# Completion tracking and pacing of the indirect embedding-row gathers in a raw Bass DLRM tower kernel

A Trainium2 kernel in raw Bass, reviewed for correctness before it was run.

## The reference

~~~python
import numpy as np
import jax
import jax.numpy as jnp
def _softmax(x, axis=-1):
    return jax.nn.softmax(x, axis=axis)
def _gelu(x):
    return jax.nn.gelu(x, approximate=True)
def _silu(x):
    return jax.nn.silu(x)
def _sigmoid(x):
    return jax.nn.sigmoid(x)
def _layernorm(x, axis=-1, eps=1e-05):
    m = jnp.mean(x, axis=axis, keepdims=True)
    v = jnp.var(x, axis=axis, keepdims=True)
    return (x - m) / jnp.sqrt(v + eps)
def _scatter_add(tgt, idx, src, axis=0):
    return tgt.at[idx].add(src)
def _segment_sum(src, seg, n):
    return jax.ops.segment_sum(src, seg, n)
kernel_name = 'mk_dlrm_tower_d1_rec_r8_24e716'
def setup_inputs(seed: int=0):
    np.random.seed(seed)
    _w = jnp.asarray
    def _rec_inputs():
        import jax
        import jax.numpy as jnp
        _tk = jax.random.key(seed)
        ids = jnp.stack([jax.random.randint(jax.random.fold_in(_tk, 200 + f), (512,), 0, v, jnp.int32) for f, v in enumerate([12500, 1250, 1250, 1000, 12500, 125000, 1250, 12500, 1250, 1000, 1000, 1250, 12500, 12500, 1250, 1000, 1000, 1000, 1250, 12500, 1250, 1000, 12500, 12500, 1000, 1000])], axis=1)
        tbl_0 = 0.05 * jax.random.normal(jax.random.fold_in(_tk, 500 + 0), (12500, 128), jnp.float32)
        tbl_1 = 0.05 * jax.random.normal(jax.random.fold_in(_tk, 500 + 1), (1250, 128), jnp.float32)
        tbl_2 = 0.05 * jax.random.normal(jax.random.fold_in(_tk, 500 + 2), (1250, 128), jnp.float32)
        tbl_3 = 0.05 * jax.random.normal(jax.random.fold_in(_tk, 500 + 3), (1000, 128), jnp.float32)
        tbl_4 = 0.05 * jax.random.normal(jax.random.fold_in(_tk, 500 + 4), (12500, 128), jnp.float32)
        tbl_5 = 0.05 * jax.random.normal(jax.random.fold_in(_tk, 500 + 5), (125000, 128), jnp.float32)
        tbl_6 = 0.05 * jax.random.normal(jax.random.fold_in(_tk, 500 + 6), (1250, 128), jnp.float32)
        tbl_7 = 0.05 * jax.random.normal(jax.random.fold_in(_tk, 500 + 7), (12500, 128), jnp.float32)
        tbl_8 = 0.05 * jax.random.normal(jax.random.fold_in(_tk, 500 + 8), (1250, 128), jnp.float32)
        tbl_9 = 0.05 * jax.random.normal(jax.random.fold_in(_tk, 500 + 9), (1000, 128), jnp.float32)
        tbl_10 = 0.05 * jax.random.normal(jax.random.fold_in(_tk, 500 + 10), (1000, 128), jnp.float32)
        tbl_11 = 0.05 * jax.random.normal(jax.random.fold_in(_tk, 500 + 11), (1250, 128), jnp.float32)
        tbl_12 = 0.05 * jax.random.normal(jax.random.fold_in(_tk, 500 + 12), (12500, 128), jnp.float32)
        tbl_13 = 0.05 * jax.random.normal(jax.random.fold_in(_tk, 500 + 13), (12500, 128), jnp.float32)
        tbl_14 = 0.05 * jax.random.normal(jax.random.fold_in(_tk, 500 + 14), (1250, 128), jnp.float32)
        tbl_15 = 0.05 * jax.random.normal(jax.random.fold_in(_tk, 500 + 15), (1000, 128), jnp.float32)
        tbl_16 = 0.05 * jax.random.normal(jax.random.fold_in(_tk, 500 + 16), (1000, 128), jnp.float32)
        tbl_17 = 0.05 * jax.random.normal(jax.random.fold_in(_tk, 500 + 17), (1000, 128), jnp.float32)
        tbl_18 = 0.05 * jax.random.normal(jax.random.fold_in(_tk, 500 + 18), (1250, 128), jnp.float32)
        tbl_19 = 0.05 * jax.random.normal(jax.random.fold_in(_tk, 500 + 19), (12500, 128), jnp.float32)
        tbl_20 = 0.05 * jax.random.normal(jax.random.fold_in(_tk, 500 + 20), (1250, 128), jnp.float32)
        tbl_21 = 0.05 * jax.random.normal(jax.random.fold_in(_tk, 500 + 21), (1000, 128), jnp.float32)
        tbl_22 = 0.05 * jax.random.normal(jax.random.fold_in(_tk, 500 + 22), (12500, 128), jnp.float32)
        tbl_23 = 0.05 * jax.random.normal(jax.random.fold_in(_tk, 500 + 23), (12500, 128), jnp.float32)
        tbl_24 = 0.05 * jax.random.normal(jax.random.fold_in(_tk, 500 + 24), (1000, 128), jnp.float32)
        tbl_25 = 0.05 * jax.random.normal(jax.random.fold_in(_tk, 500 + 25), (1000, 128), jnp.float32)
        _rk = jax.random.fold_in(_tk, 7)
        r_dense_features = -0.000520686 + 1.00062 * jax.random.normal(jax.random.fold_in(_rk, 101), (512, 128), jnp.float32)
        W_top1 = 0.0405887 * jax.random.normal(jax.random.fold_in(_tk, 801), (607, 512), jnp.float32)
        W_top2 = 0.0441942 * jax.random.normal(jax.random.fold_in(_tk, 802), (512, 256), jnp.float32)
        W_top3 = 0.0625 * jax.random.normal(jax.random.fold_in(_tk, 803), (256, 1), jnp.float32)
        b_top1 = jnp.zeros((512,), jnp.float32)
        b_top2 = jnp.zeros((256,), jnp.float32)
        return (r_dense_features, ids, tbl_0, tbl_1, tbl_2, tbl_3, tbl_4, tbl_5, tbl_6, tbl_7, tbl_8, tbl_9, tbl_10, tbl_11, tbl_12, tbl_13, tbl_14, tbl_15, tbl_16, tbl_17, tbl_18, tbl_19, tbl_20, tbl_21, tbl_22, tbl_23, tbl_24, tbl_25, W_top1, b_top1, W_top2, b_top2, W_top3)
    r_dense_features, ids, tbl_0, tbl_1, tbl_2, tbl_3, tbl_4, tbl_5, tbl_6, tbl_7, tbl_8, tbl_9, tbl_10, tbl_11, tbl_12, tbl_13, tbl_14, tbl_15, tbl_16, tbl_17, tbl_18, tbl_19, tbl_20, tbl_21, tbl_22, tbl_23, tbl_24, tbl_25, W_top1, b_top1, W_top2, b_top2, W_top3 = _rec_inputs()
    def _L0_rec_setup():
        import jax, jax.numpy as jnp
        import numpy as np
        NUM_SPARSE = 26
        EMBED_DIM = 128
        BATCH = 2048
        key = jax.random.key(seed)
        k1, k2 = jax.random.split(key)
        dense_features = jax.random.normal(k1, (BATCH, EMBED_DIM), dtype=jnp.float32)
        sparse_features = jax.random.normal(k2, (BATCH, NUM_SPARSE, EMBED_DIM), dtype=jnp.float32)
        return {'dense_features': dense_features, 'sparse_features': sparse_features}
    _L0_rec_all = _L0_rec_setup()
    _L0_rec_in = {k: v for k, v in _L0_rec_all.items() if k in ()}
    del _L0_rec_all
    return {'r_dense_features': r_dense_features, 'ids': ids, 'tbl_0': tbl_0, 'tbl_1': tbl_1, 'tbl_2': tbl_2, 'tbl_3': tbl_3, 'tbl_4': tbl_4, 'tbl_5': tbl_5, 'tbl_6': tbl_6, 'tbl_7': tbl_7, 'tbl_8': tbl_8, 'tbl_9': tbl_9, 'tbl_10': tbl_10, 'tbl_11': tbl_11, 'tbl_12': tbl_12, 'tbl_13': tbl_13, 'tbl_14': tbl_14, 'tbl_15': tbl_15, 'tbl_16': tbl_16, 'tbl_17': tbl_17, 'tbl_18': tbl_18, 'tbl_19': tbl_19, 'tbl_20': tbl_20, 'tbl_21': tbl_21, 'tbl_22': tbl_22, 'tbl_23': tbl_23, 'tbl_24': tbl_24, 'tbl_25': tbl_25, 'W_top1': W_top1, 'b_top1': b_top1, 'W_top2': W_top2, 'b_top2': b_top2, 'W_top3': W_top3}
def reference(r_dense_features, ids, tbl_0, tbl_1, tbl_2, tbl_3, tbl_4, tbl_5, tbl_6, tbl_7, tbl_8, tbl_9, tbl_10, tbl_11, tbl_12, tbl_13, tbl_14, tbl_15, tbl_16, tbl_17, tbl_18, tbl_19, tbl_20, tbl_21, tbl_22, tbl_23, tbl_24, tbl_25, W_top1, b_top1, W_top2, b_top2, W_top3):
    import jax
    import jax.numpy as jnp
    def _L0_rec_ref(dense_features, sparse_features):
        import jax, jax.numpy as jnp
        import numpy as np
        NUM_SPARSE = 26
        EMBED_DIM = 128
        BATCH = 2048
        F = NUM_SPARSE + 1
        combined = jnp.concatenate([dense_features[:, None, :], sparse_features], axis=1)
        interactions = jnp.einsum('bfd,bgd->bfg', combined, combined)
        iu, ju = jnp.triu_indices(F, k=1)
        interactions_flat = interactions[:, iu, ju]
        return jnp.concatenate([dense_features, interactions_flat], axis=1)
    e = jnp.stack([tbl_0[ids[:, 0]], tbl_1[ids[:, 1]], tbl_2[ids[:, 2]], tbl_3[ids[:, 3]], tbl_4[ids[:, 4]], tbl_5[ids[:, 5]], tbl_6[ids[:, 6]], tbl_7[ids[:, 7]], tbl_8[ids[:, 8]], tbl_9[ids[:, 9]], tbl_10[ids[:, 10]], tbl_11[ids[:, 11]], tbl_12[ids[:, 12]], tbl_13[ids[:, 13]], tbl_14[ids[:, 14]], tbl_15[ids[:, 15]], tbl_16[ids[:, 16]], tbl_17[ids[:, 17]], tbl_18[ids[:, 18]], tbl_19[ids[:, 19]], tbl_20[ids[:, 20]], tbl_21[ids[:, 21]], tbl_22[ids[:, 22]], tbl_23[ids[:, 23]], tbl_24[ids[:, 24]], tbl_25[ids[:, 25]]], axis=1)
    z = _L0_rec_ref(r_dense_features, e)
    z = z.reshape(z.shape[0], -1)
    h = jnp.concatenate([z, r_dense_features], axis=1)
    h = jnp.maximum(h @ W_top1 + b_top1, 0.0)
    h = jnp.maximum(h @ W_top2 + b_top2, 0.0)
    y = h @ W_top3
    return y
_drawn_inputs = setup_inputs
def setup_inputs(seed=0):
    import zlib
    import numpy as np
    out = dict(_drawn_inputs(seed))
    spreads = {'b_top1': (0.0, 0.1), 'b_top2': (0.0, 0.1)}
    factors = {}
    for name, (base, spread) in spreads.items():
        noise = np.random.default_rng([zlib.crc32(name.encode()), seed]).standard_normal(out[name].shape)
        drawn = base * np.exp(spread * noise) if base else spread * noise
        out[name] = jnp.asarray(drawn.astype(out[name].dtype))
    for name, factor in factors.items():
        out[name] = (out[name] * factor).astype(out[name].dtype)
    return out
~~~

## The kernel before

This version passed the check below.

~~~python
from contextlib import ExitStack
import concourse.bass as bass
from concourse import mybir
F32 = mybir.dt.float32
F32R = mybir.dt.float32r
I32 = mybir.dt.int32
ALU = mybir.AluOpType
ACT = mybir.ActivationFunctionType
P = 128
SLOTS = 32
ONEHOT = [4, 10, 11, 16, 17, 18, 22, 25, 26]
GROUPS = [[(0, 4)], [(12, 4)], [(5, 4)], [(9, 1), (19, 3)], [(23, 2)]]
def features(group):
    return [f + k for f, n in group for k in range(n)]
ORDER = [
    "h h g0:0 h g1:0 h g2:0 h g3:0 h g4:0 h h h",
    "u0:0 g0:1 u1:0 g1-4:1 u0-1:1",
    "g0-1:2 x0 l0-1:0 g2:2 l2-3:0 g3:2 e0 g4:2 y0",
    "u0:2 x1 l0:1 u1:2 l1-3:1 g0:3 e1 g1:3 y1",
    "x2 l0-1:2 g2:3 l2-3:2 g3-4:3 u0:3 x3 u1:3 e2 l0-1:3 y2 l2-3:3 e3 y3",
]
def plan_steps():
    kinds = {"h": "hot", "g": "group", "u": "gram", "l": "l1", "e": "end", "y": "y", "x": "x"}
    steps, hots = [], 0
    for word in " ".join(ORDER).split():
        kind, what = word[0], word[1:]
        if kind == "h":
            steps.append(("hot", 0, hots))
            hots += 1
        elif kind in "xey":
            steps.append((kinds[kind], int(what)))
        else:
            what, _, tile = what.partition(":")
            first, _, last = what.partition("-")
            for n in range(int(first), int(last or first) + 1):
                steps.append((kinds[kind], int(tile), n))
    return steps
def dlrm_tower(nc, dense, ids, tables, w1, b1, w2, b2, w3, out):
    B, D = dense.shape
    NF = len(tables) + 1
    N1, N2 = w2.shape
    T = B // P
    NCOL = NF - 1
    NQ = (NCOL + 3) // 4
    GB = 4
    UG = 16
    GT = 2
    UB = GB * UG
    NU = P // UB
    GC = GT * NCOL
    BK = 512
    BG = UG // 2
    NG4 = P // GB
    assert BG * GC <= BK and B == BK
    NH = len(ONEHOT)
    R8 = 8
    RP = tables[ONEHOT[0] - 1].shape[0] // R8
    NG = len(GROUPS)
    NPAIR = NF * (NF - 1) // 2
    ND = 2
    ACT_CHUNKS = (3, 6)
    DVE_CHUNKS = tuple(c for c in range(R8) if c not in ACT_CHUNKS)
    OHB = 10
    RAW = 2
    SPLIT = 2
    gathered = [f for g in GROUPS for f in features(g) if f]
    assert D == P and N1 == BK and sorted(gathered + ONEHOT) == list(range(1, NF))
    assert all(tables[f - 1].shape[0] == R8 * RP for f in ONEHOT) and w1.shape[0] == 2 * D + NPAIR
    steps = plan_steps()
    banked = [s for s in steps if s[0] in ("hot", "group")]
    def bank_of(s):
        return banked.index(s) % 2
    def stored_by_act(s):
        return s[0] == "hot" or s[2] in ((1, 3, 4) if s[1] == 0 else (0, 2, 4))
    def stored_count(s):
        return sum(stored_by_act(b) == stored_by_act(s) for b in banked[:banked.index(s) + 1])
    def pair_row(i):
        return D + i * NF - i * (i + 1) // 2
    NB = N1 // P
    SPREAD = RP // 16 * 16
    KF = 4
    FOLDED_ONES = 3 * P // 4 + NF - 1 - 4 * KF
    ONES_AT = 32 * (NCOL % 4)
    def depth(k):
        return ONES_AT + 1 if k == NQ - 1 else P
    def folds():
        for r in range(4):
            at = P // 4 * r
            k, top = KF, 4 * KF + 1
            if r == 0:
                yield k, k + 1, at + top, NF - top, KF - 1, at
                yield k + 1, k + 2, at + top + 4, NF - top - 4, KF - 2, at
            else:
                yield k, k + 2, at + top, NF - top, KF - 2, at
            if 4 * (KF + 2) + r < NCOL:
                yield k + 2, k + 3, at + top + 8, NF - top - 8, KF - 3, at
    def fold_to(i):
        for k0, k1, src, _, to, at in folds():
            if k0 <= i // 4 < k1 and src // 32 == i % 4:
                return to + i // 4 - k0, at + 32 * (i % 4) + i + 1 - src
    assert all(m <= 4 * (to + k - k0) + at // 32 + 1 for k0, k1, _, m, to, at in folds() for k in range(k0, k1))
    PACKS = len(list(folds())) + 1
    def act_stores(q):
        return q >= 2
    with ExitStack() as ctx:
        def sb(name, shape, dt=F32):
            return ctx.enter_context(nc.sbuf_tensor(name, shape, dt))
        def sem(name):
            return ctx.enter_context(nc.semaphore(name))
        ids_i = sb("ids_i", [P, T, NF - 1], I32)
        ids_f = sb("ids_f", [P, T, NF - 1])
        ids_t = sb("ids_t", [NF - 1, B], F32R)
        x_rows = sb("x_rows", [P, T, D])
        rows = sb("rows", [P, T, len(gathered), D])
        emb_t = sb("emb_t", [P, T, P, SLOTS])
        x_t = sb("x_t", [P, T, P])
        z = sb("z", [P, 2, NQ, P])
        w_pair = sb("w_pair", [P, NQ, N1])
        w_fold = sb("w_fold", [P, KF, N1])
        w_x = sb("w_x", [P, N1])
        w_2 = sb("w_2", [P, N1 // P, N2])
        w_3 = sb("w_3", [P, N2 // P])
        b_2 = sb("b_2", [P, N2 // P])
        zeros = sb("zeros", [P, 1])
        ident = sb("ident", [P, P])
        ident_r = sb("ident_r", [NF - 1, NF - 1], F32R)
        row_i = sb("row_i", [P, R8], I32)
        row_no = sb("row_no", [P, R8])
        neg_row = sb("neg_row", [P, R8])
        tab = sb("tab", [P, RAW, R8, D])
        tab_hi = sb("tab_hi", [P, SPLIT, R8, D], F32R)
        tab_lo = sb("tab_lo", [P, SPLIT, R8, D], F32R)
        hot = sb("hot", [P, OHB, B], F32R)
        away = sb("away", [P, 2, B])
        h1_t = sb("h1_t", [P, 2, NB, P])
        w_xb = h1_t[:, 1].rearrange("p c b -> p (c b)")
        h2_t = sb("h2_t", [P, N2 // P, P])
        y = sb("y", [1, P, T])
        ps = ctx.enter_context(nc.psum_tensor("ps", [P, 8, BK], F32))
        ROT, GRAM, H = 0, 2, 6
        IDV, IDA = 6, 4
        ids_in = sem("ids_in")
        x_in = sem("x_in")
        tab_in = [sem(f"tab_in{n}") for n in range(NH)]
        w_pair_in = sem("w_pair_in")
        w_fold_in = sem("w_fold_in")
        folded = [sem(f"folded{t}") for t in range(ND)]
        w_x_in = sem("w_x_in")
        w_2_in = sem("w_2_in")
        small_in = sem("small_in")
        rows_in = [[sem(f"rows_in{t}_{g}") for g in range(NG)] for t in range(T)]
        y_out = sem("y_out")
        zeros_ready = sem("zeros_ready")
        w_pair_zeroed = sem("w_pair_zeroed")
        ident_zeroed = sem("ident_zeroed")
        ident_ready = sem("ident_ready")
        row_i_ready = sem("row_i_ready")
        row_no_ready = sem("row_no_ready")
        pads_ready = sem("pads_ready")
        ids_f_ready = sem("ids_f_ready")
        ids_t_ps = sem("ids_t_ps")
        ids_t_ready = sem("ids_t_ready")
        w_x_ready = sem("w_x_ready")
        ids_bc_dve = sem("ids_bc_dve")
        ids_bc_act = sem("ids_bc_act")
        hi_ready = sem("hi_ready")
        lo_ready = sem("lo_ready")
        hot_dve = sem("hot_dve")
        away_ready = sem("away_ready")
        hot_act = sem("hot_act")
        hot_used = sem("hot_used")
        group_ps = sem("group_ps")
        stored_dve = sem("stored_dve")
        stored_act = sem("stored_act")
        gram_ps = sem("gram_ps")
        z_dve = sem("z_dve")
        z_act = sem("z_act")
        l1_ps = sem("l1_ps")
        h1_ready = sem("h1_ready")
        l2_ps = sem("l2_ps")
        h2_act = sem("h2_act")
        h2_dve = sem("h2_dve")
        y_ps = sem("y_ps")
        y_ready = sem("y_ready")
        def wait_stored(eng, s):
            eng.wait_ge(stored_act if stored_by_act(s) else stored_dve, stored_count(s))
        def wait_z(eng, units):
            eng.wait_ge(z_act, units)
            eng.wait_ge(z_dve, units)
        def wait_z_free(eng, t):
            eng.wait_ge(l1_ps, (t - 1) * NB)
        def z_copies(t, u):
            bank = GRAM + 2 * (u % 2)
            for q in range(GB):
                for r in range(4):
                    nq = len(range(r, NCOL, 4))
                    own = q % GT * NCOL
                    src = ps[32 * q:32 * q + SLOTS, bank:bank + 2, 0:BG * GC].rearrange(
                        "p k (g c) -> p k c g", g=BG)[:, :, own + r:own + NCOL:4, :]
                    dst = z[32 * r:32 * r + SLOTS, t % 2, 0:nq, q * NG4 + u * UG:q * NG4 + (u + 1) * UG].rearrange(
                        "p n (k g) -> p k n g", k=2)
                    yield q, src, dst
        def h2_ps(m):
            return ps[:, H + m, BK - N2:BK - N2 + P]
        Y_PS = ps[:, H, BK - P:BK]
        def block_ps(t, c):
            return ps[:, (ROT if t == T - 1 else H) + c % 2, c // 2 * P:(c // 2 + 1) * P]
        def group_copies(s):
            _, t, g = s
            m = 0
            for f0, n in GROUPS[g]:
                src = ps[:, ROT + bank_of(s), m * P:(m + n) * P]
                if f0 == 0:
                    yield (x_t[:, t].rearrange("p (q g) -> p q g", q=GB), src[:, 0:P].rearrange("p (g q) -> p q g", q=GB))
                yield emb_t[:, t, :, f0:f0 + n], src.rearrange("p (f b) -> p b f", f=n)
                m += n
        block = ctx.enter_context(nc.Block())
        @block.sync
        def _(sp):
            sp.dma_start(ids_i[:], ids.rearrange("(p t) f -> p t f", p=P)).then_inc(ids_in, 16)
            def load_table(n):
                if n >= RAW:
                    sp.wait_ge(lo_ready, n - RAW + 1)
                lines = tables[ONEHOT[n] - 1].rearrange("(p c) d -> p c d", c=R8)
                for p0, p1 in ((0, SPREAD), (SPREAD, RP)):
                    sp.dma_start(tab[p0:p1, n % RAW], lines[p0:p1]).then_inc(tab_in[n], 16)
            def load_pairs(first, last):
                for i in range(first, last):
                    at = 32 * (i % 4)
                    sp.dma_start(w_pair[at + i + 1:at + NF, i // 4, :],
                                 w1[pair_row(i):pair_row(i) + NF - 1 - i, :]).then_inc(w_pair_in, 16)
            for n in range(3):
                load_table(n)
            sp.dma_start(w_x[:], w1[0:D, :]).then_inc(w_x_in, 16)
            sp.dma_start(w_xb, w1[D + NPAIR:, :]).then_inc(w_x_in, 16)
            load_table(3)
            sp.wait_ge(w_pair_zeroed, 1)
            load_pairs(0, 8)
            load_table(4)
            load_pairs(8, 16)
            load_table(5)
            load_pairs(16, NCOL)
            sp.dma_start(w_pair[ONES_AT:ONES_AT + 1, NQ - 1, :],
                         b1.rearrange("(a n) -> a n", a=1)).then_inc(w_pair_in, 16)
            load_table(6)
            sp.dma_start(w_2[:], w2.rearrange("(c p) n -> p c n", p=P)).then_inc(w_2_in, 16)
            with nc.allow_non_contiguous_dma(reason="two short columns"):
                sp.dma_start(b_2[:], b2.rearrange("(m p) -> p m", p=P)).then_inc(small_in, 16)
                sp.dma_start(w_3[:], w3.rearrange("(m p) a -> p (m a)", p=P)).then_inc(small_in, 16)
            load_table(7)
            sp.wait_ge(w_pair_in, 16 * (NCOL + 1))
            sp.dma_start(w_fold[:], w_pair[:, 0:KF, :]).then_inc(w_fold_in, 16)
            load_table(8)
            sp.wait_ge(w_fold_in, 16)
            for i in range(4 * KF, NCOL):
                k, at = fold_to(i)
                sp.dma_start(w_fold[at:at + NF - 1 - i, k, :],
                             w1[pair_row(i):pair_row(i) + NF - 1 - i, :]).then_inc(w_fold_in, 16)
            sp.dma_start(w_fold[FOLDED_ONES:FOLDED_ONES + 1, KF - 1, :],
                         b1.rearrange("(a n) -> a n", a=1)).then_inc(w_fold_in, 16)
            for t in range(ND):
                wait_z(sp, (t + 1) * NU)
                for k0, k1, src, m, to, at in folds():
                    sp.dma_start(z[at:at + m, t % 2, to:to + k1 - k0, :],
                                 z[src:src + m, t % 2, k0:k1, :]).then_inc(folded[t], 16)
                sp.dma_start(z[FOLDED_ONES:FOLDED_ONES + 1, t % 2, KF - 1, :],
                             z[ONES_AT:ONES_AT + 1, t % 2, NQ - 1, :]).then_inc(folded[t], 16)
            sp.wait_ge(y_ready, T)
            sp.dma_start(out.rearrange("b a -> a b"), y[:].rearrange("a p t -> a (p t)")).then_inc(y_out, 16)
            sp.wait_ge(y_out, 16)
        @block.gpsimd
        def _(pool):
            nc.gpsimd.memset(ident[:], 0.0).then_inc(ident_zeroed, 1)
            nc.gpsimd.iota(row_i[:], pattern=[[1, R8]], base=0, channel_multiplier=R8).then_inc(row_i_ready, 1)
            pool.wait_ge(ident_zeroed, 1)
            nc.gpsimd.affine_select(out=ident[:], in_=ident[:], compare_op=ALU.not_equal, fill=1.0, base=0,
                                    pattern=[[-1, P]], channel_multiplier=1).then_inc(ident_ready, 1)
            pool.wait_ge(ids_in, 16)
            for t in range(T):
                for g, group in enumerate(GROUPS):
                    fetched = [f for f in features(group) if f]
                    for n, f in enumerate(fetched):
                        if n == 0 and g:
                            pool.wait_ge(rows_in[t][g - 1], 16 * sum(a > 0 for a in features(GROUPS[g - 1])))
                        elif n == 0 and t:
                            pool.wait_ge(rows_in[t - 1][NG - 1], 16 * len(features(GROUPS[NG - 1])))
                        pool.indirect_dma_start(
                            out=rows[:, t, gathered.index(f), :], out_offset=None, in_=tables[f - 1],
                            in_offset=bass.IndirectOffsetOnAxis(ids_i[:, t, f - 1:f], 0),
                        ).then_inc(rows_in[t][g], 16)
        @block.scalar
        def _(act):
            act.dma_start(x_rows[:], dense.rearrange("(p t) d -> p t d", p=P)).then_inc(x_in, 16)
            act.wait_ge(zeros_ready, 1)
            nc.scalar.copy(w_pair[:].rearrange("p k n -> p (k n)"),
                           zeros[:].to_broadcast([P, NQ * N1])).then_inc(w_pair_zeroed, 1)
            def split_hi(n):
                act.wait_ge(tab_in[n], 32)
                if n >= SPLIT:
                    act.wait_ge(hot_used, (n - SPLIT + 1) * R8)
                nc.scalar.copy(tab_hi[0:RP, n % SPLIT], tab[0:RP, n % RAW]).then_inc(hi_ready, 1)
            def build_hots(n):
                act.wait_ge(ids_bc_act, n + 1)
                if n == 0:
                    act.wait_ge(row_no_ready, 1)
                for m, c in enumerate(ACT_CHUNKS):
                    a = n * len(ACT_CHUNKS) + m
                    if a >= 2:
                        act.wait_ge(hot_act, a - 1)
                    nc.scalar.activation(away[0:RP, a % 2], ps[0:RP, IDA + n % 2, :], ACT.Abs,
                                         bias=neg_row[0:RP, c:c + 1]).then_inc(away_ready, 1)
                for m, c in enumerate(ACT_CHUNKS):
                    a = n * len(ACT_CHUNKS) + m
                    k = n * R8 + c
                    act.wait_ge(away_ready, a + 1)
                    if k >= OHB:
                        act.wait_ge(hot_used, k - OHB + 1)
                    nc.scalar.activation(hot[0:RP, k % OHB], away[0:RP, a % 2], ACT.Relu, bias=1.0,
                                         scale=-1.0).then_inc(hot_act, 1)
            def store_hot(s):
                _, _, n = s
                act.wait_ge(hot_used, (n + 1) * R8)
                nc.scalar.copy(emb_t[:, :, :, ONEHOT[n]],
                               ps[:, ROT + bank_of(s), :].rearrange("p (t b) -> p t b", t=T)).then_inc(stored_act, 1)
            split_hi(0)
            build_hots(0)
            split_hi(1)
            for s in steps:
                if s[0] == "hot":
                    n = s[2]
                    if n + 1 < NH:
                        build_hots(n + 1)
                    store_hot(s)
                    if n + 2 < NH:
                        split_hi(n + 2)
                elif s[0] == "group" and stored_by_act(s):
                    act.wait_ge(group_ps, s[1] * NG + s[2] + 1)
                    copies = list(group_copies(s))
                    for dst, src in copies[:-1]:
                        nc.scalar.copy(dst, src)
                    nc.scalar.copy(*copies[-1]).then_inc(stored_act, 1)
                elif s[0] == "gram":
                    _, t, u = s
                    act.wait_ge(gram_ps, t * NU + u + 1)
                    if u == 0 and t >= 2:
                        wait_z_free(act, t)
                    for q, src, dst in z_copies(t, u):
                        if act_stores(q):
                            last = nc.scalar.copy(dst, src)
                    last.then_inc(z_act, 1)
                elif s[0] == "l1":
                    _, t, c = s
                    if c == 0 and t >= 2:
                        act.wait_ge(l2_ps, 2 * (t - 1))
                    act.wait_ge(l1_ps, t * NB + c + 1)
                    nc.scalar.activation(h1_t[:, t % 2, c], block_ps(t, c), ACT.Relu).then_inc(h1_ready, 1)
                elif s[0] == "end":
                    t = s[1]
                    if t == 0:
                        act.wait_ge(small_in, 32)
                    act.wait_ge(l2_ps, 2 * t + 1)
                    if t >= 1:
                        act.wait_ge(y_ps, t)
                    nc.scalar.activation(h2_t[:, 0], h2_ps(0), ACT.Relu, bias=b_2[:, 0:1]).then_inc(h2_act, 1)
                elif s[0] == "y":
                    t = s[1]
                    act.wait_ge(y_ps, t + 1)
                    nc.scalar.copy(y[:, :, t].rearrange("a (g q) -> a q g", q=GB),
                                   Y_PS[0:1].rearrange("a (q g) -> a q g", q=GB)).then_inc(y_ready, 1)
        @block.vector
        def _(dve):
            nc.vector.memset(zeros[:], 0.0).then_inc(zeros_ready, 1)
            nc.vector.memset(emb_t[:, 0:2, :, NF:], 0.0)
            dve.wait_ge(ids_in, 16)
            nc.vector.tensor_copy(ids_f[:], ids_i[:]).then_inc(ids_f_ready, 1)
            dve.wait_ge(ident_ready, 1)
            nc.vector.tensor_copy(ident_r[:], ident[0:NF - 1, 0:NF - 1])
            dve.wait_ge(row_i_ready, 1)
            nc.vector.tensor_scalar(neg_row[:], row_i[:], -1.0, None, ALU.mult)
            nc.vector.tensor_copy(row_no[:], row_i[:]).then_inc(row_no_ready, 1)
            dve.wait_ge(ids_t_ps, 1)
            nc.vector.tensor_copy(ids_t[:], ps[0:NF - 1, IDV + 1, :]).then_inc(ids_t_ready, 1)
            dve.wait_ge(row_no_ready, 1)
            def split_lo(n):
                dve.wait_ge(hi_ready, n + 1)
                nc.vector.tensor_tensor(tab_lo[0:RP, n % SPLIT], tab[0:RP, n % RAW], tab_hi[0:RP, n % SPLIT].bitcast(F32),
                                        ALU.subtract).then_inc(lo_ready, 1)
            def build_hots(n):
                dve.wait_ge(ids_bc_dve, n + 1)
                for m, c in enumerate(DVE_CHUNKS):
                    if m == 2:
                        split_lo(n)
                    k = n * R8 + c
                    if k >= OHB:
                        dve.wait_ge(hot_used, k - OHB + 1)
                    nc.vector.tensor_scalar(hot[0:RP, k % OHB], ps[0:RP, IDV + n % 2, :], row_no[0:RP, c:c + 1],
                                            None, ALU.is_equal).then_inc(hot_dve, 1)
            build_hots(0)
            for s in steps:
                if s[0] == "hot":
                    n = s[2]
                    if n + 1 < NH:
                        build_hots(n + 1)
                    else:
                        nc.vector.memset(emb_t[:, 2:, :, NF:], 0.0)
                        nc.vector.memset(z[ONES_AT:ONES_AT + 1, :, NQ - 1, :], 1.0).then_inc(pads_ready, 1)
                        dve.wait_ge(w_x_in, 32)
                        nc.vector.tensor_tensor(w_x[:], w_x[:], w_xb, ALU.add).then_inc(w_x_ready, 1)
                elif s[0] == "group" and not stored_by_act(s):
                    dve.wait_ge(group_ps, s[1] * NG + s[2] + 1)
                    copies = list(group_copies(s))
                    for dst, src in copies[:-1]:
                        nc.vector.tensor_copy(dst, src)
                    nc.vector.tensor_copy(*copies[-1]).then_inc(stored_dve, 1)
                elif s[0] == "gram":
                    _, t, u = s
                    dve.wait_ge(gram_ps, t * NU + u + 1)
                    if u == 0 and t >= 2:
                        wait_z_free(dve, t)
                    for q, src, dst in z_copies(t, u):
                        if not act_stores(q):
                            last = nc.vector.tensor_copy(dst, src)
                    last.then_inc(z_dve, 1)
                elif s[0] == "end":
                    t = s[1]
                    if t == 0:
                        dve.wait_ge(small_in, 32)
                    dve.wait_ge(l2_ps, 2 * t + 2)
                    if t >= 1:
                        dve.wait_ge(y_ps, t)
                    nc.vector.tensor_scalar(h2_t[:, 1], h2_ps(1), b_2[:, 1:2], 0.0, ALU.add, ALU.max).then_inc(h2_dve, 1)
        @block.tensor
        def _(pe):
            pe.wait_ge(ids_f_ready, 1)
            pe.wait_ge(ident_ready, 1)
            for t in range(T):
                last = nc.tensor.transpose(ps[0:NF - 1, IDV + 1, t * P:(t + 1) * P], ids_f[:, t], ident[:])
            last.then_inc(ids_t_ps, 1)
            def broadcast_ids(n):
                picks = ident_r[:, ONEHOT[n] - 1:ONEHOT[n]].to_broadcast([NF - 1, P])
                if n >= 2:
                    pe.wait_ge(hot_dve, (n - 1) * len(DVE_CHUNKS))
                nc.tensor.matmul(ps[:, IDV + n % 2, :], picks, ids_t[:], start=True, stop=True).then_inc(ids_bc_dve, 1)
                if n >= 2:
                    pe.wait_ge(hot_act, (n - 1) * len(ACT_CHUNKS))
                nc.tensor.matmul(ps[:, IDA + n % 2, :], picks, ids_t[:], start=True, stop=True).then_inc(ids_bc_act, 1)
            def wait_bank(s):
                k = banked.index(s)
                if k >= 2:
                    wait_stored(pe, banked[k - 2])
            def x_part(t, c):
                if t * NB + c >= 2:
                    pe.wait_ge(h1_ready, t * NB + c - 1)
                nc.tensor.matmul(block_ps(t, c), w_x[:, c * P:(c + 1) * P], x_t[:, t], start=True, stop=False)
            pe.wait_ge(ids_t_ready, 1)
            broadcast_ids(0)
            broadcast_ids(1)
            for s in steps:
                if s[0] == "hot":
                    n = s[2]
                    wait_bank(s)
                    pe.wait_ge(hi_ready, n + 1)
                    bank = ps[:, ROT + bank_of(s), :]
                    for c in range(R8):
                        if c in ACT_CHUNKS:
                            pe.wait_ge(hot_act, n * len(ACT_CHUNKS) + ACT_CHUNKS.index(c) + 1)
                        else:
                            pe.wait_ge(hot_dve, n * len(DVE_CHUNKS) + DVE_CHUNKS.index(c) + 1)
                        one_hot = hot[0:RP, (n * R8 + c) % OHB]
                        nc.tensor.matmul(bank, tab_hi[0:RP, n % SPLIT, c], one_hot, start=c == 0, stop=False)
                        if c == 0:
                            pe.wait_ge(lo_ready, n + 1)
                        nc.tensor.matmul(bank, tab_lo[0:RP, n % SPLIT, c], one_hot,
                                         start=False, stop=c == R8 - 1).then_inc(hot_used, 1)
                    if n + 2 < NH:
                        broadcast_ids(n + 2)
                elif s[0] == "group":
                    _, t, g = s
                    feats = features(GROUPS[g])
                    if 0 in feats:
                        pe.wait_ge(x_in, 16)
                    pe.wait_ge(rows_in[t][g], 16 * (len(feats) - (0 in feats)))
                    wait_bank(s)
                    for m, f in enumerate(feats):
                        src = rows[:, t, gathered.index(f), :] if f else x_rows[:, t]
                        last = nc.tensor.transpose(ps[:, ROT + bank_of(s), m * P:(m + 1) * P], src, ident[:])
                    last.then_inc(group_ps, 1)
                elif s[0] == "gram":
                    _, t, u = s
                    if u == 0:
                        if t == 0:
                            pe.wait_ge(pads_ready, 1)
                        for b in [("group", t, g) for g in range(NG)] + [("hot", 0, NH - 1)]:
                            wait_stored(pe, b)
                    k = t * NU + u
                    if k >= 2:
                        wait_z(pe, k - 1)
                    for g in range(UG):
                        bank, col = GRAM + 2 * (u % 2) + g // BG, g % BG * GC
                        for q in range(0, GB, GT):
                            b0 = u * UB + g * GB + q
                            last = nc.tensor.matmul(ps[32 * q:32 * (q + GT), bank, col:col + GC],
                                                    emb_t[:, t, b0:b0 + GT, :].rearrange("p b f -> p (b f)"),
                                                    emb_t[:, t, b0:b0 + GT, 0:NCOL], start=True, stop=True)
                    last.then_inc(gram_ps, 1)
                elif s[0] == "x":
                    t = s[1]
                    if t == 0:
                        pe.wait_ge(hot_dve, NH * len(DVE_CHUNKS))
                        pe.wait_ge(hot_act, NH * len(ACT_CHUNKS))
                        pe.wait_ge(w_x_ready, 1)
                        pe.wait_ge(w_fold_in, 16 * (NCOL - 4 * KF + 2))
                    if t == ND:
                        pe.wait_ge(w_pair_in, 16 * (NCOL + 1))
                    if 1 <= t < T - 1:
                        pe.wait_ge(y_ready, t)
                    x_part(t, 1)
                    x_part(t, 0)
                elif s[0] == "l1":
                    _, t, c = s
                    cols = slice(c * P, (c + 1) * P)
                    if c >= 2:
                        x_part(t, c)
                    elif c == 0 and t < ND:
                        pe.wait_ge(folded[t], 16 * PACKS)
                    elif c == 0:
                        wait_z(pe, (t + 1) * NU)
                    weights, nk = (w_fold, KF) if t < ND else (w_pair, NQ)
                    for k in range(nk):
                        last = nc.tensor.matmul(block_ps(t, c), weights[0:depth(k), k, cols], z[0:depth(k), t % 2, k, :],
                                                start=False, stop=k == nk - 1)
                    last.then_inc(l1_ps, 1)
                elif s[0] == "end":
                    t = s[1]
                    if t == 0:
                        pe.wait_ge(w_2_in, 16)
                    elif t == T - 1:
                        pe.wait_ge(y_ready, t)
                    for m in range(N2 // P):
                        for c in range(NB):
                            if m == 0:
                                pe.wait_ge(h1_ready, t * NB + max(c + 1, NB - 1))
                            last = nc.tensor.matmul(h2_ps(m), w_2[:, c, m * P:(m + 1) * P], h1_t[:, t % 2, c],
                                                    start=c == 0, stop=c == NB - 1)
                        last.then_inc(l2_ps, 1)
                elif s[0] == "y":
                    t = s[1]
                    if t == 0:
                        pe.wait_ge(small_in, 32)
                    pe.wait_ge(h2_act, t + 1)
                    nc.tensor.matmul(Y_PS, w_3[:, 0:1].to_broadcast([P, P]), h2_t[:, 0], start=True, stop=False)
                    pe.wait_ge(h2_dve, t + 1)
                    nc.tensor.matmul(Y_PS, w_3[:, 1:2].to_broadcast([P, P]), h2_t[:, 1], start=False, stop=True).then_inc(y_ps, 1)
def kernel(**inputs):
    import numpy as _np
    import concourse.bacc as _bacc
    from concourse import mybir as _mybir
    from concourse.bass_utils import run_bass_kernel_spmd as _run
    nc = _bacc.Bacc("TRN2", target_bir_lowering=False, num_devices=1)
    arrays, aps = {}, {}
    tables = [f"tbl_{n}" for n in range(26)]
    for name in ["r_dense_features", "ids", *tables, "W_top1", "b_top1", "W_top2", "b_top2", "W_top3"]:
        a = _np.ascontiguousarray(inputs[name])
        arrays[f"in_{name}_dram"] = a
        aps[name] = nc.dram_tensor(f"in_{name}_dram", a.shape, _mybir.dt.from_np(a.dtype), kind="ExternalInput").ap()
    out = nc.dram_tensor("out_dram", (inputs["r_dense_features"].shape[0], 1), F32, kind="ExternalOutput").ap()
    dlrm_tower(nc, aps["r_dense_features"], aps["ids"], [aps[n] for n in tables], aps["W_top1"], aps["b_top1"],
               aps["W_top2"], aps["b_top2"], aps["W_top3"], out)
    r = _run(nc, [arrays], core_ids=[0])
    return r.results[0]["out_dram"]
~~~

## The change

The kernel gathers 17 embedding features for each of four batch tiles through GpSimd indirect DMAs, then transposes the rows on the TensorEngine. This version gives every gather its own completion semaphore in place of one per feature group. GpSimd issues gathers as a rolling window, waiting for the one two places back before it starts the next. The TensorEngine waits feature by feature, so the first transposes of a group can run while its later rows are still arriving.

~~~diff
--- before.py
+++ after.py
@@ -147,9 +147,9 @@
         folded = [sem(f"folded{t}") for t in range(ND)]
         w_x_in = sem("w_x_in")
         w_2_in = sem("w_2_in")
         small_in = sem("small_in")
-        rows_in = [[sem(f"rows_in{t}_{g}") for g in range(NG)] for t in range(T)]
+        rows_in = [[sem(f"rows_in{t}_{f}") for f in gathered] for t in range(T)]
         y_out = sem("y_out")
         zeros_ready = sem("zeros_ready")
         w_pair_zeroed = sem("w_pair_zeroed")
         ident_zeroed = sem("ident_zeroed")
@@ -275,20 +275,21 @@
             pool.wait_ge(ident_zeroed, 1)
             nc.gpsimd.affine_select(out=ident[:], in_=ident[:], compare_op=ALU.not_equal, fill=1.0, base=0,
                                     pattern=[[-1, P]], channel_multiplier=1).then_inc(ident_ready, 1)
             pool.wait_ge(ids_in, 16)
+            fetched = []
             for t in range(T):
-                for g, group in enumerate(GROUPS):
-                    fetched = [f for f in features(group) if f]
-                    for n, f in enumerate(fetched):
-                        if n == 0 and g:
-                            pool.wait_ge(rows_in[t][g - 1], 16 * sum(a > 0 for a in features(GROUPS[g - 1])))
-                        elif n == 0 and t:
-                            pool.wait_ge(rows_in[t - 1][NG - 1], 16 * len(features(GROUPS[NG - 1])))
-                        pool.indirect_dma_start(
-                            out=rows[:, t, gathered.index(f), :], out_offset=None, in_=tables[f - 1],
-                            in_offset=bass.IndirectOffsetOnAxis(ids_i[:, t, f - 1:f], 0),
-                        ).then_inc(rows_in[t][g], 16)
+                for group in GROUPS:
+                    for f in features(group):
+                        if f:
+                            if len(fetched) >= 2:
+                                pool.wait_ge(fetched[-2], 16)
+                            landed = rows_in[t][gathered.index(f)]
+                            pool.indirect_dma_start(
+                                out=rows[:, t, gathered.index(f), :], out_offset=None, in_=tables[f - 1],
+                                in_offset=bass.IndirectOffsetOnAxis(ids_i[:, t, f - 1:f], 0),
+                            ).then_inc(landed, 16)
+                            fetched.append(landed)
         @block.scalar
         def _(act):
             act.dma_start(x_rows[:], dense.rearrange("(p t) d -> p t d", p=P)).then_inc(x_in, 16)
             act.wait_ge(zeros_ready, 1)
@@ -478,11 +479,12 @@
                     _, t, g = s
                     feats = features(GROUPS[g])
                     if 0 in feats:
                         pe.wait_ge(x_in, 16)
-                    pe.wait_ge(rows_in[t][g], 16 * (len(feats) - (0 in feats)))
                     wait_bank(s)
                     for m, f in enumerate(feats):
+                        if f:
+                            pe.wait_ge(rows_in[t][gathered.index(f)], 16)
                         src = rows[:, t, gathered.index(f), :] if f else x_rows[:, t]
                         last = nc.tensor.transpose(ps[:, ROT + bank_of(s), m * P:(m + 1) * P], src, ident[:])
                     last.then_inc(group_ps, 1)
                 elif s[0] == "gram":
~~~

## The check

The check is the build for the chip, then a run in the instruction-level simulator with its race detector on. The run must end, and the outputs must be finite and agree with the reference within bounds. The ways it can end:

A. it passes
B. a data race: two accesses to the same memory (SBUF, PSUM or DRAM) that nothing orders, a PSUM bank conflict among them
C. a semaphore race: a wait that different increments can meet, or an increment or clear that is not ordered with a wait and can change what the wait sees
D. deadlock or hang: instructions wait on each other for ever, whether the build finds the cycle, the simulator stops, or the run times out
E. NaN or inf turns up in an output or on the way
F. wrong values: finite, but they differ from the reference by more than the check allows
G. a read of memory that was never written or still holds another tile's data, or an access out of bounds
H. the build refuses the kernel: no space, an operand or instruction that the hardware rules do not allow, or a check of the builder such as low-precision accumulation
I. the chip stops the program with an error

## The review, before the run

**Semaphore values.** `gathered` holds 3+4+4+4+2 = 17 features and T = 512/128 = 4, so 68 gathers are issued.
- Each gather increments its own `landed = rows_in[t][gathered.index(f)]` by 16, exactly once.
- Every wait on these semaphores is for 16: `pool.wait_ge(fetched[-2], 16)` and `pe.wait_ge(rows_in[t][gathered.index(f)], 16)`.
- No two DMAs share one of these semaphores. A partial count from another transfer therefore cannot satisfy a wait, and the DMA rule that only the full 16 means landed is respected.
- Indices agree on both sides: the list is built `for f in gathered` and read through `gathered.index(f)`. Feature 0 is skipped by `if f` in both places and stays covered by `x_in`.

**Rows buffer.** `rows[:, t, gathered.index(f), :]` is a distinct slice for each gather, is written once and is never reused. Its only reader is the transpose directly after its own wait. The first transpose of a group may now run before later features land, but it reads only its own slice. Group 4 has features 23 and 24 and waits for both.

**Gather window.** Before issuing gather k, Pool waits for gather k-2, so at most two are in flight. The older code allowed a whole group, up to four. Pressure on the SWDGE descriptor rings goes down. `fetched` persists across tiles, so the window carries over tile boundaries correctly. `ids_i` is still guarded by `pool.wait_ge(ids_in, 16)`.

**Deadlock.** After `ids_in` and its own `ident_zeroed`, Pool waits only on its own earlier DMAs. It depends on no PE, ACT or DVE progress, so all 68 gathers eventually complete. `ORDER` names every group 0–4 for tiles 0–3, so PE waits on every semaphore before the kernel ends. PE may stall in mid-group, but no gather needs PE to advance.

**PSUM.** `wait_bank(s)` still precedes the first transpose into `ps[:, ROT + bank_of(s), ...]`, so the ACT or DVE reader from two banked steps earlier has finished. Holding the bank half-filled while waiting for a row is harmless. Readers wait for `group_ps`, which the last transpose increments once, and PE completes matmuls in order. The counts `s[1] * NG + s[2] + 1` are unchanged.

**Lost ordering.** The removed Pool group waits ordered only gathers against other gathers. Nothing on ACT, DVE or SP used them. The PE wait moved after `wait_bank`, which drops no edge.

**Shapes, dtypes and numerics.** The gather APs, transposes, identity, copies, gram and MLP are untouched. There is no new uninitialised read: each row slice is fully written by its gather before the transpose.

**Resource count.** This place deserves the least trust. `rows_in` grows from 20 to 68 semaphores.
- The others are 2 for ids/x, 9 `tab_in`, 2 for w_pair/w_fold, 2 `folded`, 3 for w_x/w_2/small, `y_out`, and 32 engine semaphores from `zeros_ready` to `y_ready`, for 51 in all.
- The total goes from 71 to 119, plus whatever the block barrier takes.
- The Trainium skill's overview page gives 256 hardware semaphores per NeuronCore, so 119 fits that figure.
- The kernel does not show how many of the 256 the builder may hand out after runtime reservations. If fewer than about 120 are left, allocation would fail at build. The names `rows_in{t}_{f}` are unique.

Apart from that limit, each suspicion is closed by a quoted line.

Chances: A 0.72, B 0.03, C 0.02, D 0.03, E 0.01, F 0.02, G 0.01, H 0.15, I 0.01.

Forecast: A.

## The result

The version passed the check. It also gave the right result on a Trainium2 chip.

## An earlier try

An earlier version of this change failed with a semaphore race:

~~~text
SemaphoreRace: Pool (I-165) waits for semaphore $118 rows_in0_0 >= 16, which can be met by Pool (I-159) (incremented it to 16) and also by Pool (I-162) (incremented it to 32): on hardware the wait may pass after either.
~~~

From that version to this one:

~~~diff
--- before.py
+++ after.py
@@ -148,7 +148,7 @@
         w_x_in = sem("w_x_in")
         w_2_in = sem("w_2_in")
         small_in = sem("small_in")
-        rows_in = [[sem(f"rows_in{t}_{g}") for g in range(NG)] for t in range(T)]
+        rows_in = [[sem(f"rows_in{t}_{f}") for f in gathered] for t in range(T)]
         y_out = sem("y_out")
         zeros_ready = sem("zeros_ready")
         w_pair_zeroed = sem("w_pair_zeroed")
@@ -278,15 +278,17 @@
             pool.wait_ge(ids_in, 16)
             fetched = []
             for t in range(T):
-                for g, group in enumerate(GROUPS):
-                    for n, f in enumerate(k for k in features(group) if k):
-                        if len(fetched) >= 2:
-                            pool.wait_ge(*fetched[-2])
-                        pool.indirect_dma_start(
-                            out=rows[:, t, gathered.index(f), :], out_offset=None, in_=tables[f - 1],
-                            in_offset=bass.IndirectOffsetOnAxis(ids_i[:, t, f - 1:f], 0),
-                        ).then_inc(rows_in[t][g], 16)
-                        fetched.append((rows_in[t][g], 16 * (n + 1)))
+                for group in GROUPS:
+                    for f in features(group):
+                        if f:
+                            if len(fetched) >= 2:
+                                pool.wait_ge(fetched[-2], 16)
+                            landed = rows_in[t][gathered.index(f)]
+                            pool.indirect_dma_start(
+                                out=rows[:, t, gathered.index(f), :], out_offset=None, in_=tables[f - 1],
+                                in_offset=bass.IndirectOffsetOnAxis(ids_i[:, t, f - 1:f], 0),
+                            ).then_inc(landed, 16)
+                            fetched.append(landed)
         @block.scalar
         def _(act):
             act.dma_start(x_rows[:], dense.rearrange("(p t) d -> p t d", p=P)).then_inc(x_in, 16)
@@ -478,9 +480,10 @@
                     feats = features(GROUPS[g])
                     if 0 in feats:
                         pe.wait_ge(x_in, 16)
-                    pe.wait_ge(rows_in[t][g], 16 * (len(feats) - (0 in feats)))
                     wait_bank(s)
                     for m, f in enumerate(feats):
+                        if f:
+                            pe.wait_ge(rows_in[t][gathered.index(f)], 16)
                         src = rows[:, t, gathered.index(f), :] if f else x_rows[:, t]
                         last = nc.tensor.transpose(ps[:, ROT + bank_of(s), m * P:(m + 1) * P], src, ident[:])
                     last.then_inc(group_ps, 1)
~~~

## Which parts matter

Each of these was run through the same check:

- the change without its part at lines 151 to 151 (from `rows_in = [[sem(f"rows_in{t}_{g}") for g in range(NG)] for t in range(`) of the kernel before: was refused by the build ("IndexError: list index out of range /   line 569, in kernel: dlrm_tower(nc, aps["r_dense_features"], aps["ids"], [aps[n] for n in tables], aps["W_top1"], aps["b_top1"], /   line 271, in dlrm_tower: @block.gpsimd")
- the change without its part at lines 279 to 290 (from `for t in range(T):`) of the kernel before: failed with a semaphore race ("SemaphoreRace: PE (I-1008) waits for semaphore $118 rows_in0_1 >= 16, which can be met by Pool (I-159) (incremented it to 16) and also by Pool (I-165) (incremented it to 48): on hardware the wait may pass after either.")
- the change without its part at lines 482 to 485 (from `pe.wait_ge(rows_in[t][g], 16 * (len(feats) - (0 in feats)))`) of the kernel before: deadlocked ("DeadlockException: Deadlock detected! / simulate(): machine quiescent with 8 timeline(s) still parked — deadlock: /   core 0 I-1053: parked on SemWait { wait: SyncWait { sync_type: semaphore, id: 118, ant_name: Some("rows_in0_1"), wait_mode: sem_ge_imm, wait_value: Some(48), wait_reg: None }, receive_overhead_ns: 12 }")

## Why

**One semaphore per gather.** Pool now ends each gather with `.then_inc(landed, 16)`, where `landed = rows_in[t][gathered.index(f)]`. The list is built with `for f in gathered`, so there are 17 semaphores for each of four tiles. Each is incremented once, by 16, and every wait on it is for 16. No other transfer can help fill that count.

**Why sharing fails once the waits are partial.** The Trainium skill's page "DMA: Bandwidth & Descriptors" says the engines of a DMA finish independently and, for a DMA issued from GpSimd, each of the 16 adds one. Two transfers in flight on one semaphore can therefore reach 16 between them before the first has landed. The version before the change shared a semaphore across a group, but every wait was for the group's full count. That count needs all the gathers, so sharing was sound there.

**The earlier try decides this.** It kept `rows_in[t][g]` while pacing with `pool.wait_ge(*fetched[-2])`. Group 0 gathers features 1, 2 and 3. Before the third gather, Pool waited for 16, the first gather's count, while the second gather could still be in flight on the same semaphore. The tool reported that the wait `>= 16` could be met by I-159 (to 16) and also by I-162 (to 32).

**Increment and wait had to change together.** Each part was left out in turn:
- Without the new list there are five semaphores per tile, while `gathered.index(f)` runs to 16. The build stopped with "IndexError: list index out of range".
- Without the new Pool loop, the three gathers of group 0 all increment index 0. Its name is `rows_in0_1`, because `gathered[0]` is feature 1. PE's wait for 16 there could be met by I-159 (to 16) and by I-165 (to 48), which is a semaphore race.
- Without the new PE waits, code order is as follows. Pool's first gather, feature 1 of tile 0, adds 16 to `rows_in[0][0]`. PE's first group step, the third word of `ORDER`, then asks it for 16 * (4 - 1) = 48. No other instruction increments that semaphore, so PE waits for increments that no engine will ever make. The report shows `id: 118` with `wait_value: Some(48)`.

**Rows buffer.** Each slice `rows[:, t, gathered.index(f), :]` is written by one gather and never reused. The transpose that reads it follows `pe.wait_ge(rows_in[t][gathered.index(f)], 16)` directly. The guard `if f` leaves feature 0 to `x_in`; without the guard, `gathered.index(0)` would raise an error (not run).

**PSUM bank.** `wait_bank(s)` still stands before the first transpose. `group_ps` is still incremented once, on the last transpose, so the ACT and DVE counts are unchanged. PE may pause inside a group, but Pool's gathers wait on nothing from PE.

**Not settled.** By the code, no data in `rows` needs the window of two, since nothing there is overwritten; whether descriptor space on the Pool queue needs some window is not shown. Other window sizes, or none, were not run. The effect on speed is not shown. The build accepted 119 kernel semaphores, but the builder's limit is not shown.

## On a chip

This version also gave the right result on a Trainium2 chip, as the result states, but one right run does not cover every timing of the gathers. That each wait holds under any timing rests on the code, one increment of 16 and waits of 16 per semaphore, together with the skill's rule that only the full 16 means the data has landed. The earlier shared-semaphore try was not shown on a chip. By its code PE still waited for each group's full count, so the wait that raced only paced Pool and guarded no read of `rows`.

## The review in hindsight

The forecast of A was right. The deciding step was in the first section: "No two DMAs share one of these semaphores. A partial count from another transfer therefore cannot satisfy a wait". That is what keeps this version clear of the earlier try's race. The review also checked that Pool and PE use the same index, which the runs with a part left out show to be necessary.

Its largest doubt was 0.15 on H for the semaphore count, and the build closed it. The review's count of 119 is correct. The tool messages allow a later estimate: 18 semaphores are declared before the `rows_in` list, and the first of that list is $118. If numbers are handed out in order, the kernel starts at 100 and ends at 218, below 256. That ordering is an inference and is not shown. Before the build, the code alone could not give the starting number, so some weight on H was reasonable.

## What to carry to other kernels

When DMA pacing is changed from whole-group waits to waits on single transfers, check each wait against every DMA that can be in flight on the same semaphore. Here the shared semaphores were sound while every wait was for the total of all the increments its semaphore ever gets; a wait on a partial count could be met by another transfer in flight on the same semaphore. Then change the allocation, the increments and every consumer's wait together: here each one left behind gave a build error, a semaphore race or a deadlock.
